# A change to a kernel

A Trainium2 kernel in Tile. Each change is traced through the code before it is run; then its result is given, and at the end why.

## The inputs

From the reference program:

~~~python
kernel_name = 'mk_gnn_resnorm_d4_gnn_r16_8f65f5'
~~~

The reference program's inputs, by name, type and shape:

~~~text
x: float32 [6250, 256]
src: int32 [106250]
dst: int32 [106250]
edge_type_16: int32 [106250]
edge_type_32: int32 [106250]
edge_weight1: float32 [106250, 1]
L0_gnn_W_l: float32 [256, 256]
L0_gnn_b_l: float32 [256]
L0_gnn_W_r: float32 [256, 256]
L0_gnn_gamma: float32 [256]
L0_gnn_beta: float32 [256]
L1_gnn_relvectors: float32 [16, 256]
L1_gnn_w_ih: float32 [768, 256]
L1_gnn_w_hh: float32 [768, 256]
L1_gnn_b_ih: float32 [768]
L1_gnn_b_hh: float32 [768]
L2_gnn_bases: float32 [8, 256, 256]
L2_gnn_w_comp: float32 [32, 8]
L3_gnn_W_qkv: float32 [256, 768]
L3_gnn_W_o: float32 [256, 256]
L3_gnn_ln1_g: float32 [256]
L3_gnn_ln1_b: float32 [256]
L3_gnn_W_i: float32 [256, 1024]
L3_gnn_W_out2: float32 [1024, 256]
L3_gnn_ln2_g: float32 [256]
L3_gnn_ln2_b: float32 [256]
~~~

## The kernel

This version passes the check below. Parts that the changes do not touch are left out, as marked.

~~~python
from contextlib import ExitStack
import numpy as np
import concourse.bass as bass
import concourse.tile as tile
from concourse import mybir
from concourse._compat import with_exitstack
F32 = mybir.dt.float32
F32R = mybir.dt.float32r
BF16 = mybir.dt.bfloat16
I32 = mybir.dt.int32
AF = mybir.ActivationFunctionType
ALU = mybir.AluOpType
# ... lines 13 to 16 left out
PSUM = bass.MemoryType.PSUM
DRAM = bass.MemoryType.DRAM
N, D, E = 6250, 256, 106250
NP = N + 128
K = 16
LB = 43
STEP = 128 * K - LB
G = -(-E // STEP)
# ... lines 25 to 29 left out
WD = WQ + LB + 128
NBAD = 10
# ... lines 32 to 34 left out
    return bass.AP(tensor=ap.tensor, offset=ap.offset, ap=[[0, p]] + [list(s) for s in ap.ap[1:]])
class _Gnn:
    def __init__(self, ctx, tc, a):
        self.ctx, self.tc, self.nc, self.a = ctx, tc, tc.nc, a
    def setup(self):
        nc, a = self.nc, self.a
        cp = self.cp = self.ctx.enter_context(self.tc.tile_pool(name="const", bufs=1))
        dp = self.ctx.enter_context(self.tc.tile_pool(name="dram", bufs=1, space=DRAM))
# ... lines 43 to 45 left out
        self.xq = dp.tile([NP, 4 * D], F32, name="xq")
        self.lanes = dp.tile([G, 4, 128], F32, name="lanes")
        self.pick = dp.tile([G * 4, 128, 2, 4, 128], BF16, name="pick")
# ... lines 49 to 57 left out
        self.slot = ep.tile([128, G, K], I32, name="slot")
# ... lines 59 to 67 left out
        self.ident = cp.tile([128, 128], F32, name="ident")
# ... lines 69 to 72 left out
        raw = cp.tile([128, G + 1], F32, name="raw")
# ... lines 74 to 80 left out
        with self.tc.tile_pool(name="setup", bufs=1) as sp:
# ... lines 82 to 86 left out
        self.w1 = xs.enter_context(self.tc.tile_pool(name="w1", bufs=1))
# ... lines 88 to 125 left out
        st = pool.tile([128, 6], F32, name="st")[0:n]
        nc.vector.bn_stats(st, y)
        mv = pool.tile([128, 2], F32, name="mv")[0:n]
# ... lines 129 to 142 left out
    def layer0(self, background):
# ... lines 144 to 146 left out
        with ExitStack() as ctx:
# ... lines 148 to 179 left out
                        S = sp.tile([128, 128], F32, name="S")
# ... lines 181 to 193 left out
                            pv = ps.tile([128, 2], F32, name="po")
                        S = sp.tile([128, 128], F32, name="S")
# ... lines 196 to 208 left out
                pt = ps.tile([128, 2, 128], F32, name="pt")
# ... lines 210 to 213 left out
                po = ps.tile([128, D], F32, name="po")
# ... lines 215 to 227 left out
                on = wk.tile([128, D], F32, name="on", bufs=2)
                nc.scalar.activation(on, ob, AF.Copy, scale=ss)
                pu = ps.tile([128, 2, 128], F32, name="pt")
# ... lines 231 to 244 left out
            with tc.tile_pool(name="ownp", bufs=1) as op:
# ... lines 246 to 255 left out
            A, B = (self.w1.tile([128, 2], F32, name=n) for n in "AB")
# ... lines 257 to 275 left out
        pt = ps.tile([128, 2, 128], F32, name="pt")[0:G, 0]
# ... lines 277 to 280 left out
    def close_up(self, pp):
# ... lines 282 to 284 left out
        with self.tc.tile_pool(name="close", bufs=1, side="right") as sp:
            for t in range(2):
                n = 4 * min(GB, G - GB * t)
                tile_ = lambda name, dt=I32, w=WD: sp.tile([4 * GB, w], dt, name=name)[0:n]
                def load(name, dt=I32, w=WD + 2):
                    v = tile_(name, dt, w)
                    nc.sync.dma_start(v, a[name][t, 0:n])
                    return v
# ... lines 293 to 306 left out
                sh, n1, m, P = tile_("sh"), tile_("n1", F32, WD + 1), tile_("m"), tile_("P")
# ... lines 308 to 325 left out
                W, A = src[:, 0:WD].bitcast(F32), sh
# ... lines 327 to 340 left out
                P = P[:, 0:WQ]
                def turned(out, v, add=None):
                    pt = pp.tile([128, 4, 128], F32, name="pt")[:, :, 0:n]
# ... lines 344 to 384 left out
        mv = pool.tile([128, 2, 2], F32, name="mvb")
# ... lines 386 to 397 left out
    def activate(self):
        nc, tc, a = self.nc, self.tc, self.a
        A, B = self.AB
# ... lines 401 to 404 left out
        with ExitStack() as ctx:
            pool = lambda n, b, **k: ctx.enter_context(tc.tile_pool(name=n, bufs=b, **k))
            wk, sm, ps = pool("l0k2", 3, reuse_waits="tile"), pool("l0m2", 6), pool("l0p2", 4, space=PSUM)
            ctx.enter_context(tc.manual_schedule(engines=ORDERED))
            xs, rT, pt, mv, hl, yn = self.residuals, {}, {}, {}, {}, {}
            def relu(q):
                rT[q] = wk.tile([128, 2, B3, 128], F32, name="rT")
                for h in range(2):
                    nc.scalar.activation(rT[q][:, h, 0:size(q)], outT[:, q * B3:q * B3 + size(q), h], AF.Relu,
                                         bias=B[:, h:h + 1], scale=A[:, h:h + 1])
# ... lines 415 to 421 left out
            def stats(q):
                mv[q] = sm.tile([128, B3, 2], F32, name="mvs")
                st = sm.tile([128, B3, 6], F32, name="st")
# ... lines 425 to 428 left out
            def root(q):
                nc.scalar.activation(mv[q][:, 0:size(q), 1], mv[q][:, 0:size(q), 1], AF.Sqrt, bias=self.eps(1e-5))
            def shift(q):
                n = size(q)
                nc.vector.reciprocal(mv[q][:, 0:n, 1], mv[q][:, 0:n, 1])
                nc.vector.scalar_tensor_tensor(mv[q][:, 0:n, 0], mv[q][:, 0:n, 0], -1.0, mv[q][:, 0:n, 1], ALU.mult, ALU.mult)
            def norm(q):
                n = size(q)
                nc.scalar.activation(yn[q][:, 0], pt[q][0][:, 0], AF.Identity,
                                     bias=mv[q][:, 0, 0:1], scale=mv[q][:, 0, 1:2])
# ... lines 439 to 443 left out
            def high(q):
                n = size(q)
                hl[q] = wk.tile([128, B3, 2, D], F32R, name="hl")
# ... lines 447 to 459 left out
    def weights1(self, ps):
        nc, tc, a = self.nc, self.tc, self.a
        wp = self.w1
# ... lines 463 to 469 left out
        with tc.tile_pool(name="l1b", bufs=1) as sp:
# ... lines 471 to 477 left out
            for c in range(3):
                pr = ps.tile([128, D], F32, name="po")[0:16]
# ... lines 480 to 488 left out
    def layer1(self):
        nc, tc, a = self.nc, self.tc, self.a
        load = self.weights2()
        with ExitStack() as ctx:
            pool = lambda n, b, **k: ctx.enter_context(tc.tile_pool(name=n, bufs=b, **k))
            wp, ps = pool("l1w", 1), pool("l1p", 1, space=PSUM)
# ... lines 495 to 501 left out
            sp, wk, sm, gp = pool("l1s", 24), pool("l1k", 2), pool("l1m", 4), pool("l1g", 20)
            ctx.enter_context(tc.manual_schedule(engines=ORDERED))
            chunks = [(g, j) for g in range(G) for j in range(OWN)]
            AHEAD = 10
            o, ready = {}, {}
            def fetch(g, j):
# ... lines 508 to 513 left out
                S = sp.tile([128, 128], F32R, name="S")
# ... lines 515 to 518 left out
            def add(g, j):
# ... lines 520 to 522 left out
                t, S, Sb = ready.pop((g, j))
# ... lines 524 to 531 left out
            def rows(g):
                nr = self.node0(g)
                hl = hls[g] = wk.tile([128, 2, D], F32, name="hl", bufs=3)
# ... lines 535 to 540 left out
            def gru(g):
# ... lines 542 to 550 left out
                pt = ps.tile([128, 4, 128], F32, name="pt")
# ... lines 552 to 589 left out
                st = sm.tile([128, 6], F32, name="st6")
                nc.vector.bn_stats(st, y)
                mv = sm.tile([128, 2], F32, name="mv")
# ... lines 593 to 602 left out
            load = load(wk)
# ... lines 604 to 620 left out
    def weights2(self):
        nc, tc, a = self.nc, self.tc, self.a
        st = self.stack2 = ExitStack()
        wp = st.enter_context(tc.tile_pool(name="w2", bufs=1, side="right"))
# ... lines 625 to 629 left out
        def load(pool):
            for b in range(8):
                self.split(pool, bases[:, :, b], a["bases"][b].rearrange("(h p) o -> p h o", p=128))
                yield
            for c in range(0, 3 * D, D):
                self.split(pool, Wqkv[:, :, :, c:c + D], a["Wqkv"].rearrange("(h p) o -> p h o", p=128)[:, :, c:c + D])
                yield
            nc.sync.dma_start(b2, _bc(a["ln2"][1:2]))
            wc = pool.tile([96, 8], F32, name="wc")
            for i in range(3):
                nc.sync.dma_start(wc[32 * i:32 * i + 32], a["wcomp"])
            for i in range(3):
                part = slice(32 * i, 32 * i + 32)
                nc.vector.tensor_copy(wc3[part], wc[part])
                for _ in range(i):
                    nc.vector.tensor_tensor(wc[part], wc[part], wc3[part], ALU.subtract)
                    nc.vector.tensor_copy(wc3[part], wc[part])
            yield
        return load
    def split(self, pool, out, src):
        nc = self.nc
        raw = pool.tile([128, 2, D], F32, name="raw", bufs=1)
        nc.sync.dma_start(raw, src)
        nc.scalar.copy(out[:, 0], raw)
        nc.vector.tensor_tensor(out[:, 1], raw, out[:, 0].bitcast(F32), ALU.subtract)
    def windows(self, pp):
# ... lines 656 to 658 left out
        with self.tc.tile_pool(name="winp", bufs=1) as sp:
# ... lines 660 to 663 left out
                pt = pp.tile([128, 4, 128], F32, name="pt").rearrange("p a b -> p (a b)")[:, 0:(g1 - g0) * K]
# ... lines 665 to 670 left out
    def slots(self, pp):
        nc = self.nc
        with self.tc.tile_pool(name="slotp", bufs=1, side="right") as sp:
# ... lines 674 to 677 left out
            ps = [pp.tile([128, 4, 128], F32, name="pt").rearrange("p a b -> p (a b)")[:, 0:n] for _ in range(2)]
# ... lines 679 to 693 left out
    def layer2(self):
        nc, tc, a = self.nc, self.tc, self.a
        load = self.weights3()
        with ExitStack() as ctx:
            pool = lambda n, b, **k: ctx.enter_context(tc.tile_pool(name=n, bufs=b, **k))
            wp, wk, sm = pool("l2w", 1), pool("l2k", 2), pool("l2m", 4)
            gp = pool("l2g", 13)
# ... lines 701 to 713 left out
            def at(step, rank, f, *args):
                plan.setdefault(step, []).append((rank, f, args))
            class Group:
# ... lines 717 to 816 left out
                def combine(o, q):
                    if q == 0:
                        o.po = ps.tile([128, D], F32, name="po")
# ... lines 820 to 822 left out
                def stats(o, i):
                    if i == 0:
                        o.y = wk.tile([128, D], F32, name="y")
                        nc.vector.scalar_tensor_tensor(o.y, o.po, 0.0, o.x, ALU.max, ALU.add)
                        o.st = sm.tile([128, 6], F32, name="st")
                        nc.vector.bn_stats(o.st, o.y)
                    elif i == 1:
                        o.mv = sm.tile([128, 2], F32, name="mv")
# ... lines 831 to 833 left out
                def norm(o):
# ... lines 835 to 837 left out
                    o.xq = wk.tile([128, 4, D], F32, name="xq")
                    nc.scalar.activation(o.xq[:, 0], o.y, AF.Identity, bias=mv[:, 0:1], scale=mv[:, 1:2])
                def turn(o):
                    o.pt = ps.tile([128, 2, 128], F32, name="pt")
# ... lines 842 to 854 left out
                def query(o, i):
                    if i == 0:
                        o.pq = ps.tile([128, D], F32, name="pt")
# ... lines 858 to 866 left out
                def store_xq(o):
                    nc.vector.tensor_tensor(o.qh[:, 1], o.pq, o.xq[:, 2], ALU.subtract)
                    nc.sync.dma_start(self_.xq[bass.ds(o.row, 128), :], o.xq.rearrange("p h d -> p (h d)"))
            self_ = self
            terms = [(h, b, i, j) for i, js in ((0, (0, 1)), (1, (0,))) for h in range(2) for b in range(8) for j in js]
            small = [(h, i, j) for i, j in ((0, 0), (0, 1), (1, 0)) for h in range(2)]
            groups = [Group(g) for g in range(G)]
            for i in range(8):
                at(OWN * (4 + i) + 11, 9, next, load, None)
# ... lines 876 to 878 left out
    def sort(self):
        nc, tc, a = self.nc, self.tc, self.a
        W = NSORT // 128
        with ExitStack() as ctx:
            pp = ctx.enter_context(tc.tile_pool(name="sortp", bufs=2, space=PSUM))
# ... lines 884 to 888 left out
            sp = ctx.enter_context(tc.tile_pool(name="sort", bufs=1, side="right"))
# ... lines 890 to 895 left out
            pi = sp.tile([128, 1], I32, name="pi")
            nc.gpsimd.iota(pi, pattern=[[0, 1]], base=0, channel_multiplier=1)
            bit = sp.tile([128, 7], I32, name="bit")
            for m in range(7):
                nc.vector.tensor_scalar(bit[:, m:m + 1], pi, m, 1, ALU.logical_shift_right, ALU.bitwise_and)
# ... lines 901 to 916 left out
            def transpose():
                for q in range(W // 512):
                    pt = pp.tile([128, 4, 128], F32, name="pt")
                    for i in range(4):
                        nc.tensor.transpose(pt[:, i], buf[cur][:, (4 * q + i) * 128:(4 * q + i + 1) * 128], self.ident)
                    nc.scalar.copy(buf[1 - cur][:, q * 512:(q + 1) * 512], pt.rearrange("p a b -> p (a b)"))
            for k in range(1, 18):
# ... lines 924 to 926 left out
                elif k < 10:
# ... lines 928 to 930 left out
                elif k == 10:
# ... lines 932 to 962 left out
    def by_source(self, buf, pp):
# ... lines 964 to 971 left out
        at = lambda off, ap: bass.AP(tensor=keys.tensor, offset=keys.offset + off, ap=ap)
        with tc.tile_pool(name="bysrc", bufs=1) as sp:
# ... lines 974 to 976 left out
            nk = sp.tile([128, G], I32, name="nk")
            nc.sync.dma_start(nk, at(LB, [[0, 128], [STEP, G]]))
# ... lines 979 to 986 left out
            nc.vector.tensor_scalar(nk, nk, 13, 0x1FFF, ALU.logical_shift_right, ALU.bitwise_and)
            n3 = self.n3 = cp.tile([128, G + 1], F32, name="n3")
            nc.vector.tensor_copy(n3[:, 0:G], nk)
# ... lines 990 to 993 left out
            nc.vector.tensor_tensor(rel, ef, n3[:, 0:G, None].to_broadcast([128, G, K]), ALU.subtract)
# ... lines 995 to 1004 left out
            for i, j in ((0, 0), (1, K - 1)):
                col = sp.tile([128, G], F32, name=f"col{i}")
                nc.vector.tensor_copy(col, rel[:, :, j])
                pt = pp.tile([128, 4, 128], F32, name="pt")[0:G, 0]
                nc.tensor.transpose(pt, col, self.ident)
                nc.scalar.copy(ft[:, i], pt)
# ... lines 1011 to 1027 left out
    def pickers(self, g, ps, wk):
        nc = self.nc
        sts = []
        for q in range(6):
            for i in range(4):
                c = 4 * q + i
                if c < K:
                    if i == 0:
                        sts.append(wk.tile([128, 2, 4, 128], BF16, name="st", bufs=6))
# ... lines 1037 to 1040 left out
            if q > 1:
                st, n4 = sts[q - 2], min(4, K - 4 * (q - 2))
                pS = ps.tile([128, 4, 128], BF16, name="pS")
                for i in range(n4):
                    nc.tensor.transpose(pS[:, i], st[:, 0, i], self.identb)
                nc.scalar.copy(st[:, 1, 0:n4], pS[:, 0:n4])
                nc.sync.dma_start(self.pick[g * 4 + q - 2][:, :, 0:n4], st[:, :, 0:n4])
            yield
    def weights3(self):
        nc, tc, a = self.nc, self.tc, self.a
        self.stack3 = ExitStack()
        wp = self.stack3.enter_context(tc.tile_pool(name="l3w", bufs=1))
        def load():
            Wo = wp.tile([128, 2, D], F32, name="Wo")
            nc.sync.dma_start(Wo, a["Wo"].rearrange("(h p) o -> p h o", p=128))
            ln1 = wp.tile([128, 2, 2], F32, name="ln1")
            nc.sync.dma_start(ln1, a["ln1"])
# ... lines 1058 to 1067 stand in the diff
                yield
            steps, carry = [], []
            for i in range(2):
                steps.append(wp.tile([128, 8 * K + 1], F32, name=f"steps{i}"))
# ... lines 1072 to 1091 stand in the diff
            ctx.enter_context(tc.manual_schedule(engines=ORDERED | {mybir.EngineType.Pool}))
            plan = {}
            def at(step, rank, f, *args):
# ... lines 1095 to 1101 stand in the diff
                        at(s + j * 4 // 5 + 33, 3, o.add, j)
                    for q in range(NQ):
# ... lines 1104 to 1110 stand in the diff
                        at(s + p, 2, o.query, p)
                        at(s + p + 2, 3, o.multiply, p)
                    at(s + 14, 6, o.limits)
                    at(s + 19, 1, o.scan)
                    at(s + 21, 1, o.up)
                    at(s + 23, 1, o.across)
                    at(s + 25, 6, o.back)
# ... lines 1118 to 1122 left out
                    at(s + 52, 4, o.project)
                    left = G - 1 - g
                    e = s + K * left
                    last = lambda n, *v: e + v[left] if left < len(v) else s + n
                    at(last(54, 53), 0, o.residual)
                    st = last(56, 53)
                    for i in range(2):
# ... lines 1130 to 1159 stand in the diff
                        o.row = nc.values_load(self_.n3i[0:1, g:g + 1], engines=SP, min_val=0, max_val=N,
                                               skip_runtime_bounds_check_because=CHECKED)
                        Q = wk.tile([128, 2, D], F32, name="Q", bufs=2)
                        nc.sync.dma_start(Q.rearrange("p h d -> p (h d)"), self_.xq[bass.ds(o.row, 128), 2 * D:])
                        o.Q = Q.bitcast(F32R)
                        o.s = wk.tile([128, 8, K], F32, name="s", bufs=3)
                    if j % 4 == 0:
# ... lines 1167 to 1176 stand in the diff
                    for j in range(p, min(p + 2, K)):
                        for h in range(2):
                            nc.tensor.matmul(pq[:, j - p], o.ST[j // 4][:, j % 4], o.Q[:, h], start=h == 0, stop=h == 1)
                def multiply(o, p):
                    q, n = p // 4, min(2, K - p)
                    if p % 4 == 0:
                        o.pr[q] = wk.tile([128, 4, D], F32, name="pr")
                    i = p % 4
                    nc.vector.tensor_tensor(o.pr[q][:, i:i + n], o.pq.pop(p)[:, 0:n], o.t[q][:, i:i + n, 0], ALU.mult)
                def reduce(o, q):
                    n = size(q)
# ... lines 1188 to 1194 stand in the diff
                                   self_.step[:, o.g, None, :].to_broadcast([128, 8, K]))
                def scan(o):
                    st, s = steps[o.g % 2], o.s
                    m1 = wk.tile([128, 8, K], F32, name="m1", bufs=1)
                    nc.vector.tensor_tensor_scan(flat(m1), st[:, 0:8 * K], flat(s), -BIG, ALU.add, ALU.max)
                    m = o.m = wk.tile([128, 8, K], F32, name="m")
                    nc.vector.tensor_tensor_scan(flat(m)[:, ::-1], st[:, 1:][:, ::-1], flat(m1)[:, ::-1], -BIG, ALU.add, ALU.max)
                def up(o):
                    pl = o.pl = ps.tile([128, 512], F32, name="pl")
                    nc.tensor.transpose(pl[0:8, 0:128], o.m[:, :, K - 1], self_.ident)
                    nc.tensor.transpose(pl[0:8, 128:256], o.m[:, :, 0], self_.ident)
                def across(o):
                    up = o.pl[0:8, 0:256].rearrange("p (i n) -> p i n", i=2)
                    ca, ln = carry[o.g % 2], o.ln
                    nc.vector.tensor_tensor(ca[:, 0, 1:128], up[:, 0, 0:127], ln[:, 0, 1:128], ALU.add)
                    nc.vector.tensor_tensor(ca[:, 1, 0:127], up[:, 1, 1:128], ln[:, 1, 0:127], ALU.add)
                    co = o.co = wk.tile([8, 2, 128], F32, name="co", bufs=1)
                    nc.vector.tensor_tensor_scan(co[:, 0], ln[:, 2], ca[:, 0], -BIG, ALU.add, ALU.max)
                    nc.vector.tensor_tensor_scan(co[:, 1][:, ::-1], ln[:, 3][:, ::-1], ca[:, 1][:, ::-1], -BIG, ALU.add, ALU.max)
                def back(o):
                    for i in range(2):
                        nc.tensor.transpose(o.pl[:, 256 + 8 * i:264 + 8 * i], o.co[:, i], self_.ident[0:8, 0:8])
                def weigh(o):
# ... lines 1218 to 1223 left out
                        nc.vector.tensor_tensor(m, m, mm[:, i], ALU.max)
                    nc.vector.tensor_tensor(s, s, m, ALU.subtract)
                def exp(o):
                    nc.scalar.activation(o.s, o.s, AF.Exp, scale=1.0 / 32.0 ** 0.5)
                    o.weights(0)
                def weights(o, q):
                    n = size(q)
# ... lines 1231 to 1240 stand in the diff
                    if q:
                        o.weights(q)
                    vw = o.vw[q]
                    w = o.s[:, :, 4 * q:4 * q + n].rearrange("p h j -> p j h")
                    e = nc.gpsimd if q == NQ - 1 else nc.vector
                    e.tensor_tensor(vw[:, 0:n, 0:D].rearrange("p j (h d) -> p j h d", h=8),
                                            o.t[q][:, 0:n, 1].rearrange("p j (h d) -> p j h d", h=8),
                                            w[:, :, :, None].to_broadcast([128, n, 8, 32]), ALU.mult)
                def add(o, j):
                    if j == 0:
                        o.pa = ps.tile([128, D + 8], F32, name="pa")
                    nc.tensor.matmul(o.pa, o.S[j // 4][:, j % 4], o.vw[j // 4][:, j % 4], start=j == 0, stop=j == K - 1)
                def divide(o, i):
                    if i == 0:
                        o.x = nk.tile([128, D], F32, name="x")
                        nc.sync.dma_start(o.x, self_.xq[bass.ds(o.row, 128), 0:D])
                        o.dn = sm.tile([128, 8], F32, name="dn")
                        nc.vector.tensor_scalar(o.dn, o.pa[:, D:], 1e-30, None, ALU.max)
                    elif i == 1:
                        nc.vector.reciprocal(o.dn, o.dn)
                    else:
                        o.att = nk.tile([128, D], F32, name="att")
                        nc.vector.tensor_tensor(heads(o.att), heads(o.pa[:, 0:D]), o.dn[:, :, None].to_broadcast([128, 8, 32]), ALU.mult)
                def turn_att(o):
                    pt = ps.tile([128, 2, 128], F32, name="pt")
                    for h in range(2):
                        nc.tensor.transpose(pt[:, h], o.att[:, h * 128:(h + 1) * 128], self_.ident)
                    o.T = nk.tile([128, 2, 128], F32, name="T")
                    nc.scalar.copy(o.T, pt)
                def project(o):
                    o.po = ps.tile([128, D], F32, name="pt")
                    for h in range(2):
                        nc.tensor.matmul(o.po, o.T[:, h], Wo[:, h], start=h == 0, stop=h == 1)
                def residual(o):
                    o.y = nk.tile([128, D], F32, name="y")
                    nc.vector.tensor_tensor(o.y, o.po, o.x, ALU.add)
                def stats(o, i):
                    if i == 0:
                        o.six = sm.tile([128, 6], F32, name="st6")
                        nc.vector.bn_stats(o.six, o.y)
                    else:
                        o.mv = sm.tile([128, 2], F32, name="mv", bufs=8)
                        nc.vector.bn_aggr(o.mv, o.six)
# ... lines 1284 to 1322 stand in the diff
                        nc.vector.scalar_tensor_tensor(v, v, mv[:, 0:1], g2, ALU.subtract, ALU.mult)
                    elif i == 1:
                        nc.vector.reciprocal(mv[:, 1:2], mv[:, 1:2])
                    else:
                        nc.vector.scalar_tensor_tensor(v, v, mv[:, 1:2], o.x, ALU.mult, ALU.add)
                def shift(o, i):
                    if i == 0:
                        return nc.vector.reciprocal(o.mv[:, 1:2], o.mv[:, 1:2])
                    nc.vector.scalar_tensor_tensor(o.mv[:, 0:1], o.mv[:, 0:1], -1.0, o.mv[:, 1:2], ALU.mult, ALU.mult)
# ... lines 1332 to 1337 stand in the diff
                for _, f, args in sorted(plan[step], key=lambda e: e[0]):
                    f(*args)
    def note(self, col, v, op=ALU.max):
        self.nc.vector.tensor_reduce(self.bad[0:v.shape[0], col:col + 1], v, AX.XY if len(v.shape) == 3 else AX.X, ALU.max)
    def check_destinations(self):
        nc, tc = self.nc, self.tc
        W = NSORT // 128
        with tc.tile_pool(name="chk", bufs=1) as sp:
# ... lines 1346 to 1351 left out
            nc.vector.tensor_tensor(t, d[:, 1:], d[:, 0:W], ALU.subtract)
# ... lines 1353 to 1367 left out
    def check_sources(self):
        nc, tc = self.nc, self.tc
        with tc.tile_pool(name="chk3", bufs=1) as sp:
            c = sp.tile([128, G], F32, name="c")
            nc.vector.tensor_tensor(c, self.n3[:, 1:], self.n3[:, 0:G], ALU.subtract)
# ... lines 1373 to 1377 left out
    def verdict(self):
        nc, tc = self.nc, self.tc
        with tc.tile_pool(name="ver", bufs=1) as sp, tc.tile_pool(name="verp", bufs=1, space=PSUM) as pp:
# ... lines 1381 to 1385 left out
            pr = pp.tile([1, NBAD], F32, name="pr")
            nc.tensor.transpose(pr, col, self.ident[0:NBAD, 0:NBAD])
            one = sp.tile([1, 1], F32, name="one")
            nc.vector.tensor_reduce(one, pr, AX.X, ALU.add)
# ... lines 1390 to 1392 left out
    def general(self):
# ... lines 1394 to 1399 left out
        with ExitStack() as ctx:
            pool = lambda n, b, **k: ctx.enter_context(tc.tile_pool(name=n, bufs=b, **k))
            wp, wk, ps = pool("gw", 1), pool("gk", 1), pool("gp", 1, space=PSUM)
# ... lines 1403 to 1408 left out
            idb = wp.tile([128, 128], F32, name="low")
            nc.vector.tensor_tensor(idb, self.iof, self.iop, ALU.is_lt)
            def load(name, src, shape, **k):
                t = wp.tile(shape, F32, name=name)
                nc.sync.dma_start(t, src)
                return t
            def fill(acc, v):
                w = acc.shape[1]
                z = wp.tile([128, w], F32, name=f"fill{w}")
                nc.vector.memset(z, v)
                with tc.For_i(0, TR, 128) as i:
                    nc.sync.dma_start(acc[bass.ds(i, 128), :], z)
            def chunk(i, key):
                e = wk.tile([128, 4], I32, name="e")
                nc.sync.dma_start(e, a["edges"][bass.ds(i, 128), :])
# ... lines 1424 to 1427 left out
                pt = ps.tile([128, 128], F32, name="pt")
                nc.tensor.transpose(pt, kb, self.ident)
                M = wk.tile([128, 128], F32, name="M")
# ... lines 1431 to 1435 left out
                nc.vector.tensor_tensor(r[:, 1:2], r[:, 1:2], kf, ALU.subtract)
                nc.vector.tensor_tensor(r[:, 1:2], r[:, 1:2], r[:, 0:1], ALU.mult)
                nc.vector.tensor_tensor(r[:, 1:2], r[:, 1:2], kf, ALU.add)
                row = wk.tile([128, 1], I32, name="row")
                nc.vector.tensor_copy(row, r[:, 1:2])
                return e, M, row
# ... lines 1442 to 1445 left out
            def combine(acc, row, M, v, op=ALU.add):
                w = v.shape[1]
                t = fetch(f"r{w}", acc, row, w)
# ... lines 1449 to 1455 left out
                put(acc, row, t)
            def put(acc, row, t):
                nc.gpsimd.indirect_dma_start(out=acc, out_offset=bass.IndirectOffsetOnAxis(ap=row, axis=0),
# ... lines 1459 to 1463 left out
            def rows(name, table, i, n, w):
                t = wk.tile([128, w], F32, name=name)
                nc.sync.dma_start(t[0:n], table[bass.ds(i, n), :])
                return t
            def turned(name, v, n):
                w = v.shape[1] // 128
                t = wk.tile([128, w, 128], F32, name=name)
                for h in range(w):
                    pt = ps.tile([128, 128], F32, name="pt")
                    nc.tensor.transpose(pt[:, 0:n], v[0:n, h * 128:(h + 1) * 128], self.ident[0:n, 0:n])
                    nc.vector.tensor_copy(t[:, h, 0:n], pt[:, 0:n])
                return t
            def product(out, terms, n):
                for i, (l, r) in enumerate(terms):
                    nc.tensor.matmul(out[0:n], l[:, 0:n], r, start=i == 0, stop=i == len(terms) - 1)
            def norm(y, n, eps):
                mv = self.norm_stats(wk, y[0:n], eps)
                nc.vector.tensor_scalar(y[0:n], y[0:n], mv[:, 0:1], mv[:, 1:2], ALU.subtract, ALU.mult)
# ... lines 1482 to 1484 left out
            with tc.For_i(0, EC, 128) as i:
                e, M, row = chunk(i, 1)
# ... lines 1487 to 1489 left out
                combine(accs[D + 1], row, M, v)
            Wl, Wr = load("gWl", w2(a["WlT"]), [128, 2, D]), load("gWr", w2(a["WrT"]), [128, 2, D])
            bl = load("gbl", _bc(a["bl"]), [128, D])
            gam, bet = load("ggam", _bc(a["bn"][0:1]), [128, D]), load("gbet", _bc(a["bn"][1:2]), [128, D])
            tot = wp.tile([128, 2, D], F32, name="gtot")
            nc.vector.memset(tot, 0.0)
            def sage(i, n):
# ... lines 1497 to 1500 left out
                nc.vector.reciprocal(d[0:n], d[0:n])
                nc.vector.tensor_scalar(g[0:n, 0:D], g[0:n, 0:D], d[0:n], None, ALU.mult)
                gT, xT = turned("gT", g[:, 0:D], n), turned("xT", x, n)
                po = ps.tile([128, D], F32, name="po")
                product(po, list(zip(two(gT), two(Wl))) + list(zip(two(xT), two(Wr))), n)
                o = wk.tile([128, D], F32, name="o")
                nc.vector.tensor_tensor(o[0:n], po[0:n], bl[0:n], ALU.add)
# ... lines 1508 to 1512 left out
                nc.vector.reciprocal(d[0:n], d[0:n])
                nc.vector.tensor_scalar(o[0:n], o[0:n], d[0:n], None, ALU.mult)
                nc.vector.tensor_tensor(tot[0:n, 0], tot[0:n, 0], o[0:n], ALU.add)
                nc.sync.dma_start(mid[bass.ds(i, n), :], o[0:n])
            blocks(sage)
            onem = wp.tile([128, 128], F32, name="onem")
            nc.vector.memset(onem, 1.0)
            mean = wp.tile([128, 2, D], F32, name="gmean")
            def total(j):
                po = ps.tile([128, D], F32, name="po")
                nc.tensor.matmul(po, onem, tot[:, j], start=True, stop=True)
                nc.vector.tensor_scalar(mean[:, j], po, 1.0 / N, None, ALU.mult)
            total(0)
            def spread(i, n):
                o = rows("o", mid, i, n, D)
                nc.vector.tensor_tensor(o[0:n], o[0:n], mean[0:n, 0], ALU.subtract)
# ... lines 1529 to 1547 left out
            with tc.For_i(0, EC, 128) as i:
                e, M, row = chunk(i, 1)
# ... lines 1550 to 1555 left out
            def gru(i, n):
# ... lines 1557 to 1561 left out
                for out, l, W, b in ((gi, rT, Wih, bih), (gh, hT, Whh, bhh)):
                    for c in range(3):
                        po = ps.tile([128, D], F32, name="po")
# ... lines 1565 to 1582 left out
            with tc.For_i(0, EC, 128) as i:
                e, M, row = chunk(i, 1)
# ... lines 1585 to 1594 left out
            def rgcn(i, n):
# ... lines 1596 to 1598 left out
                po = ps.tile([128, D], F32, name="po")
# ... lines 1600 to 1607 left out
                    pc = ps.tile([128, D], F32, name="po")
# ... lines 1609 to 1614 left out
            with tc.For_i(0, EC, 128) as i:
                e, M, row = chunk(i, 0)
# ... lines 1617 to 1628 left out
                    pt = ps.tile([128, 128], F32, name="pt")
# ... lines 1630 to 1635 left out
            with tc.For_i(0, EC, 128) as i:
                e, M, row = chunk(i, 0)
# ... lines 1638 to 1645 left out
            Wo, Wi = load("gWo", w2(a["Wo"]), [128, 2, D]), load("gWi", w2(a["Wi"]), [128, 2, 1024])
            Wu = load("gWu", w2(a["Wu"]), [128, 8, D])
            lns = [load(f"gln{i}", _bc(r), [128, D]) for i, r in enumerate(
                (a["lnr"][0:1], a["lnr"][1:2], a["ln2"][0:1], a["ln2"][1:2]))]
            def last(i, n):
                g = rows("g264", accs[D + 8], i, n, D + 8)
                x = rows("x", xs[2], i, n, D)
                d = wk.tile([128, 8], F32, name="s8")
                nc.vector.tensor_scalar(d[0:n], g[0:n, D:], 1e-30, None, ALU.max)
                nc.vector.reciprocal(d[0:n], d[0:n])
                o = wk.tile([128, D], F32, name="o")
                nc.vector.tensor_tensor(heads(o)[0:n], heads(g[:, 0:D])[0:n], d[0:n, :, None].to_broadcast([n, 8, 32]), ALU.mult)
                oT = turned("gT", o, n)
                po = ps.tile([128, D], F32, name="po")
                product(po, list(zip(two(oT), two(Wo))), n)
                p = wk.tile([128, D], F32, name="sq")
                nc.vector.tensor_tensor(p[0:n], po[0:n], x[0:n], ALU.add)
                norm(p, n, 1e-12)
                nc.vector.tensor_tensor(p[0:n], p[0:n], lns[0][0:n], ALU.mult)
                nc.vector.tensor_tensor(p[0:n], p[0:n], lns[1][0:n], ALU.add)
                pT = turned("xT", p, n)
                u = wk.tile([128, 1024], F32, name="u1024")
                for c in range(4):
                    pi = ps.tile([128, D], F32, name="po")
                    product(pi, [(pT[:, k], Wi[:, k, c * D:(c + 1) * D]) for k in range(2)], n)
                    nc.scalar.activation(u[0:n, c * D:(c + 1) * D], pi[0:n], AF.Gelu)
                uT = turned("zT", u, n)
                po = ps.tile([128, D], F32, name="po")
                product(po, list(zip(two(uT), two(Wu))), n)
                y = wk.tile([128, D], F32, name="y")
                nc.vector.tensor_tensor(y[0:n], po[0:n], p[0:n], ALU.add)
                norm(y, n, 1e-12)
                nc.vector.tensor_tensor(y[0:n], y[0:n], lns[2][0:n], ALU.mult)
                nc.vector.tensor_tensor(y[0:n], y[0:n], lns[3][0:n], ALU.add)
                nc.vector.tensor_tensor(y[0:n], y[0:n], x[0:n], ALU.add)
                norm(y, n, 1e-5)
                nc.sync.dma_start(a["out"][bass.ds(i, n), :], y[0:n])
# ... lines 1683 to 1740 left out
def _layout(x, src, dst, edge_type_16, edge_type_32, edge_weight1, **w):
    src, dst = np.asarray(src), np.asarray(dst)
    pick = STEP * np.arange(G)[:, None] + np.arange(128 * K)[None]
# ... lines 1744 to 1750 left out
        at = STEP * np.arange(2 * GB)[:, None] + (0 if same else WQ) * np.arange(4)[None]
# ... lines 1752 to 1806 left out
~~~

## The check

Each version is built for the chip and then run in the instruction-level simulator with its race detector on. The run must end, and the outputs must be finite and agree with the reference within bounds. A version can fail by a data race, a semaphore race, a deadlock, NaN or inf, wrong values, a read of memory that it has not written, or a refusal by the build. The simulator fills memory that was never written with NaN and refuses most reads of bytes that still belong to an earlier tile. Tile gives a tile its slot at its first write; tiles of one tag take their slots in the order in which the code first writes them, while other ready work may be reordered; a deadlock over slots is found when the kernel is built.

## Change 1, to the kernel above

~~~diff
--- before.py
+++ after.py
@@ -1058,10 +1058,6 @@
             g2 = wp.tile([128, D], F32, name="g2")
             nc.sync.dma_start(g2, _bc(a["ln2"][0:1]))
             yield
-            Wi = wp.tile([128, 2, 1024], F32, name="Wi")
-            for h in range(2):
-                nc.sync.dma_start(Wi[:, h], a["Wi"][128 * h:128 * h + 128])
-                yield
             Wu = wp.tile([128, 8, D], F32, name="Wu")
             for h in range(0, 8, 4):
                 nc.sync.dma_start(Wu[:, h:h + 4], a["Wu"].rearrange("(h p) o -> p h o", p=128)[:, h:h + 4])
@@ -1072,20 +1068,23 @@
                 nc.vector.memset(steps[i][:, 8 * K:], -BIG)
                 carry.append(wp.tile([8, 2, 128], F32, name=f"carry{i}"))
                 nc.vector.memset(carry[i], -BIG)
-            self.w3 = Wo, Wi, Wu, ln1, g2, steps, carry
+            self.w3 = Wo, Wu, ln1, g2, steps, carry
             yield
         return load()
     def layer3(self):
         nc, tc, a = self.nc, self.tc, self.a
         NQ = -(-K // 4)
-        AHEAD = 8
+        AHEAD = 6
+        PAIRED = (G - 5) // 2 * 2
         self.eps(1e-12)
         with ExitStack() as ctx:
             pool = lambda n, b, **k: ctx.enter_context(tc.tile_pool(name=n, bufs=b, reuse_waits="tile", **k))
-            wk, sm, nk = pool("l3k", 2), pool("l3m", 3), pool("l3n", 2)
-            gp = pool("l3g", 11)
+            wp, wk, sm, nk = pool("l3v", 1), pool("l3k", 2), pool("l3m", 3), pool("l3n", 2)
+            gp = pool("l3g", 10)
             ps = pool("l3p", 1, space=PSUM)
-            Wo, Wi, Wu, ln1, g2, steps, carry = self.w3
+            Wo, Wu, ln1, g2, steps, carry = self.w3
+            Wi = wp.tile([128, 2, 2, 1024], F32R, name="Wi")
+            small = [(h, i, j) for i, j in ((0, 0), (0, 1), (1, 0)) for h in range(2)]
             flat = lambda v: v.rearrange("p h j -> p (h j)")
             heads = lambda v: v.rearrange("p (h d) -> p h d", h=8)
             size = lambda q: min(4, K - 4 * q)
@@ -1095,7 +1094,7 @@
                 plan.setdefault(step, []).append((rank, f, args))
             class Group:
                 def __init__(o, g):
-                    o.g, o.t, o.st, o.ST, o.S, o.vw, o.pq, o.pr = g, {}, {}, {}, {}, {}, {}, {}
+                    o.g, o.t, o.st, o.ST, o.S, o.vw, o.pq, o.pr, o.u = g, {}, {}, {}, {}, {}, {}, {}, {}
                     s = K * g
                     for j in range(K):
                         at(s + j - AHEAD, 0, o.fetch, j)
@@ -1104,7 +1103,7 @@
                         at(s + 4 * q - 11, 0, o.sources, q)
                         at(s + 4 * q - 7, 5, o.turn, q)
                         at(s + 4 * q + 5, 4, o.reduce, q)
-                        at(s + 3 * q + 21, 5, o.pick, q)
+                        at(s + 3 * q + 22, 5, o.pick, q)
                         at(s + 3 * q + 27, 5, o.spread, q)
                         at(s + (31, 34, 36, 37)[q], 4, o.scale, q)
                     for p in range(0, K, 2):
@@ -1130,30 +1129,44 @@
                         at(st, 2 + i, o.stats, i)
                     at(last(60, 54), 7, o.root, 1e-12)
                     ce = last(64, 55)
-                    at(ce, 4.5, o.center, 0)
-                    at(ce + 1, 1, o.center, 1)
-                    at(last(66, 57), 4, o.turn_pre)
-                    wi, n = last(69, 59, 55), 4 if left < 2 else 2
-                    for c in range(0, 8, n):
-                        at(wi + c, 4, o.widen, c, n)
-                    na = last(75, 66, 60)
-                    for c in range(9):
-                        at(na + (c // 2 if left < 2 else c), 4, o.narrow, c)
-                    st = last(87, 72, 66, 52)
+                    for i in range(3):
+                        at(ce + (i > 1), (4.5, 4.7, 0)[i], o.center, i)
+                    at(last(67, 57), 4, o.turn_pre)
+                    if g < PAIRED and g % 2 == 0:
+                        late = 16
+                    elif g < PAIRED:
+                        late = 0
+                        at(s + 70, 2.5, o.split)
+                        at(s + 77, 4.2, o.keep)
+                        for c in range(8):
+                            at(s + 72 + 4 * c, 4, o.widen2, c)
+                        for n in range(16):
+                            at(s + 79 + n // 4 * 8 + (0, 1, 3, 4)[n % 4], 4.3, o.narrow2, n)
+                        at(s + 107, 5, o.copy2)
+                    else:
+                        late = 0
+                        wi, n = last(0, 59, 55, 38, 29, 20), 4 if left < 2 else 2
+                        for c in range(0, 8, n):
+                            at(wi + c, 4, o.widen, c, n)
+                        na = last(0, 66, 60, 45, 36, 28)
+                        for c in range(9):
+                            at(na + c // 2, 4, o.narrow, c)
+                    s += late
+                    st = last(108, 72, 66, 52, 42, 34)
                     for i in range(2):
-                        at(st, 3 * i, o.stats, i)
-                    at(last(92, 73, 73, 54), 7, o.root, 1e-12)
-                    se = last(99, 75, 75, 59, 49)
+                        at(st, 2.5 + 2.5 * i, o.stats, i)
+                    at(last(108, 73, 73, 54, 44, 44), 7, o.root, 1e-12)
+                    se = last(115, 75, 75, 59, 49, 48)
                     for i in range(3):
                         at(se, 2 + 1.5 * i, o.second, i)
-                    st = last(102, 76, 76, 60, 51)
+                    st = last(118, 76, 76, 60, 51, 50)
                     for i in range(2):
                         at(st, 2.5 + i, o.stats, i)
-                    at(last(108, 77, 77, 73, 54), 7, o.root, 1e-5)
-                    sh = last(112, 78, 78, 75, 58)
+                    at(last(124, 77, 77, 73, 54, 54), 7, o.root, 1e-5)
+                    sh = last(128, 78, 78, 75, 58, 58)
                     for i in range(2):
                         at(sh, 2.5 + 1.5 * i, o.shift, i)
-                    at(last(114, 79, 79, 76, 60), 6, o.store)
+                    at(last(130, 79, 79, 76, 60, 60), 6, o.store)
                 def fetch(o, j):
                     g, q = o.g, j // 4
                     if j == 0:
@@ -1167,10 +1180,10 @@
                         o.t[q] = gp.tile([128, 4, 2, D], F32, name="t")
                     self_.gather(o.t[q][:, j % 4].rearrange("p h d -> p (h d)"), self_.kv[0:N], self_.idx3[:, g, j:j + 1])
                 def sources(o, q):
-                    o.st[q] = wk.tile([128, 4, 128], BF16, name="st", bufs=3)
+                    o.st[q] = wk.tile([128, 4, 128], BF16, name="st")
                     nc.sync.dma_start(o.st[q][:, 0:size(q)], self_.pick[o.g * 4 + q][:, 1, 0:size(q)])
                 def turn(o, q):
-                    o.ST[q] = wk.tile([128, 4, 128], F32R, name="ST", bufs=4)
+                    o.ST[q] = wk.tile([128, 4, 128], F32R, name="ST", bufs=3)
                     nc.scalar.copy(o.ST[q][:, 0:size(q)], o.st[q][:, 0:size(q)])
                 def query(o, p):
                     pq = o.pq[p] = ps.tile([128, 2, D], F32, name="pq", bufs=3)
@@ -1188,7 +1201,7 @@
                     nc.vector.tensor_reduce(o.s[:, :, 4 * q:4 * q + n].rearrange("p h j -> p j h"),
                                             o.pr.pop(q)[:, 0:n].rearrange("p j (h d) -> p j h d", h=8), AX.X, ALU.add)
                 def limits(o):
-                    o.ln = wk.tile([8, 4, 128], F32, name="ln")
+                    o.ln = wk.tile([8, 4, 128], F32, name="ln", bufs=1)
                     src = self_.lanes[o.g]
                     nc.sync.dma_start(o.ln, bass.AP(tensor=src.tensor, offset=src.offset, ap=[[0, 8], [128, 4], [1, 128]]))
                     nc.scalar.copy(steps[o.g % 2][:, 0:8 * K].rearrange("p (h j) -> p h j", h=8),
@@ -1231,10 +1244,10 @@
                     vw = o.vw[q] = wk.tile([128, 4, D + 8], F32, name="vw", bufs=3)
                     nc.scalar.copy(vw[:, 0:n, D:], o.s[:, :, 4 * q:4 * q + n].rearrange("p h j -> p j h"))
                 def pick(o, q):
-                    o.st[q] = wk.tile([128, 4, 128], BF16, name="sb", bufs=3)
+                    o.st[q] = wk.tile([128, 4, 128], BF16, name="sb")
                     nc.sync.dma_start(o.st[q][:, 0:size(q)], self_.pick[o.g * 4 + q][:, 0, 0:size(q)])
                 def spread(o, q):
-                    o.S[q] = wk.tile([128, 4, 128], F32, name="S", bufs=4)
+                    o.S[q] = wk.tile([128, 4, 128], F32, name="S", bufs=3)
                     nc.scalar.copy(o.S[q][:, 0:size(q)], o.st[q][:, 0:size(q)])
                 def scale(o, q):
                     n = size(q)
@@ -1284,39 +1297,73 @@
                 def root(o, e):
                     nc.scalar.activation(o.mv[:, 1:2], o.mv[:, 1:2], AF.Sqrt, bias=self_.eps(e))
                 def center(o, i):
-                    if i == 0:
-                        return nc.vector.reciprocal(o.mv[:, 1:2], o.mv[:, 1:2])
-                    nc.vector.tensor_scalar(o.y, o.y, o.mv[:, 0:1], o.mv[:, 1:2], ALU.subtract, ALU.mult)
+                    if i < 2:
+                        return o.shift(i)
+                    nc.scalar.activation(o.y, o.y, AF.Identity, bias=o.mv[:, 0:1], scale=o.mv[:, 1:2])
                 def turn_pre(o):
-                    pre = o.pre = nk.tile([128, 2, 128], F32, name="pre")
+                    n = o.g % 2 if o.g < PAIRED else 0
+                    if n:
+                        o.pre, o.hl = groups[o.g - 1].pre, groups[o.g - 1].hl
+                    else:
+                        o.pre = nk.tile([128, 2, 2, 128], F32, name="pre")
+                        if o.g < PAIRED:
+                            o.hl = nk.tile([128, 2, 2, 2, 128], F32R, name="hl")
                     pt = ps.tile([128, 512], F32, name="pl")[:, 0:256].rearrange("p (h n) -> p h n", h=2)
                     for h in range(2):
                         nc.tensor.transpose(pt[:, h], o.y[:, h * 128:(h + 1) * 128], self_.ident)
                     for h in range(2):
-                        nc.scalar.activation(pre[:, h], pt[:, h], AF.Identity, bias=ln1[:, h, 1:2], scale=ln1[:, h, 0:1])
+                        nc.scalar.activation(o.pre[:, h, n], pt[:, h], AF.Identity, bias=ln1[:, h, 1:2], scale=ln1[:, h, 0:1])
+                    if o.g < PAIRED:
+                        nc.scalar.copy(o.hl[:, 0, :, n], o.pre[:, :, n])
+                def split(o):
+                    nc.vector.tensor_tensor(o.hl[:, 1], o.pre, o.hl[:, 0].bitcast(F32), ALU.subtract)
+                def keep(o):
+                    o.pu = ps.tile([128, 2, D], F32, name="pu")
+                    for n in range(2):
+                        for h in range(2):
+                            nc.tensor.matmul(o.pu[:, n, h * 128:(h + 1) * 128], o.pre[:, h, n], self_.ident,
+                                             start=n + h == 0, stop=False)
+                def widen2(o, c):
+                    if c % 2 == 0:
+                        o.pi = ps.tile([128, 2, D], F32, name="pi")
+                    for k, (h, i, j) in enumerate(small):
+                        nc.tensor.matmul(o.pi[:, c % 2], Wi[:, i, h, c * 128:(c + 1) * 128],
+                                         o.hl[:, j, h].rearrange("p g n -> p (g n)"), start=k == 0, stop=k == 5)
+                    if c % 2:
+                        o.u[c // 2] = nk.tile([128, 2, D], F32, name="u", bufs=3)
+                        nc.scalar.activation(o.u[c // 2], o.pi, AF.Gelu)
+                def narrow2(o, n):
+                    c, i = n // 2, n % 2
+                    nc.tensor.matmul(o.pu[:, i], o.u[c // 2][:, c % 2, i * 128:(i + 1) * 128], Wu[:, c], start=False, stop=n == 15)
+                def copy2(o):
+                    y = nk.tile([128, 2, D], F32, name="yb")
+                    nc.scalar.copy(y, o.pu)
+                    for p, i in ((groups[o.g - 1], 0), (o, 1)):
+                        p.y = y[:, i]
+                        p.load_x()
+                def load_x(o):
+                    o.x = nk.tile([128, D], F32, name="xb", bufs=3)
+                    nc.sync.dma_start(o.x, self_.xq[bass.ds(o.row, 128), D:2 * D])
                 def widen(o, c, n):
-                    if c == 0:
-                        o.u = nk.tile([128, 8, 128], F32, name="u")
-                    if n == 2:
-                        pi = ps.tile([128, 2, 128], F32, name="pi")
-                    else:
-                        pi = ps.tile([128, 2, D], F32, name="pq", bufs=3).rearrange("p i (j n) -> p (i j) n", j=2)
+                    if c % 4 == 0:
+                        o.u[c // 4] = nk.tile([128, 2, D], F32, name="u", bufs=3).rearrange("p i (j n) -> p (i j) n", j=2)
+                    pi = ps.tile([128, 2, D], F32, name="pi" if n == 2 else "pq", bufs=1 if n == 2 else 3)
+                    pi = pi.rearrange("p i (j n) -> p (i j) n", j=2)[:, 0:n]
                     for i in range(n):
                         for h in range(2):
-                            nc.tensor.matmul(pi[:, i], Wi[:, h, (c + i) * 128:(c + i + 1) * 128], o.pre[:, h],
+                            nc.tensor.matmul(pi[:, i], self_.Wi[:, h, (c + i) * 128:(c + i + 1) * 128], o.pre[:, h, 0],
                                              start=h == 0, stop=h == 1)
-                    nc.scalar.activation(o.u[:, c:c + n], pi, AF.Gelu)
+                    nc.scalar.activation(o.u[c // 4][:, c % 4:c % 4 + n], pi, AF.Gelu)
                 def narrow(o, c):
                     if c == 0:
-                        o.po = ps.tile([128, D], F32, name="pu")
+                        o.po = ps.tile([128, 2, D], F32, name="pu")[:, 0]
                     if c < 8:
-                        return nc.tensor.matmul(o.po, o.u[:, c], Wu[:, c], start=c == 0, stop=False)
+                        return nc.tensor.matmul(o.po, o.u[c // 4][:, c % 4], Wu[:, c], start=c == 0, stop=False)
                     for h in range(2):
-                        nc.tensor.matmul(o.po[:, h * 128:(h + 1) * 128], o.pre[:, h], self_.ident, start=False, stop=h == 1)
-                    o.y = nk.tile([128, D], F32, name="y2", bufs=3)
+                        nc.tensor.matmul(o.po[:, h * 128:(h + 1) * 128], o.pre[:, h, 0], self_.ident, start=False, stop=h == 1)
+                    o.y = gp.tile([128, 4, 2, D], F32, name="t")[:, 0, 0]
                     nc.scalar.copy(o.y, o.po)
-                    o.x = nk.tile([128, D], F32, name="xb")
-                    nc.sync.dma_start(o.x, self_.xq[bass.ds(o.row, 128), D:2 * D])
+                    o.load_x()
                 def second(o, i):
                     v, mv = o.y, o.mv
                     if i == 0:
@@ -1332,6 +1379,20 @@
                 def store(o):
                     nc.scalar.activation(o.y, o.y, AF.Identity, bias=o.mv[:, 0:1], scale=o.mv[:, 1:2])
                     nc.sync.dma_start(a["out"][bass.ds(o.row, 128), :], o.y)
+            def load(i):
+                self_.raw = nk.tile([128, 2, D], F32, name="u", bufs=3).rearrange("p i n -> p (i n)")
+                nc.sync.dma_start(self_.raw, a["Wi"][128 * (i // 2):128 * (i // 2) + 128, i % 2 * 512:i % 2 * 512 + 512])
+            def parts(i):
+                to = lambda j: Wi[:, j, i // 2, i % 2 * 512:i % 2 * 512 + 512]
+                nc.scalar.copy(to(0), self_.raw)
+                nc.vector.tensor_tensor(to(1), self_.raw, to(0).bitcast(F32), ALU.subtract)
+            def whole():
+                self_.Wi = gp.tile([128, 4, 2, D], F32, name="t").rearrange("p i j n -> p (i j n)").rearrange("p (h n) -> p h n", h=2)
+                nc.sync.dma_start(self_.Wi, a["Wi"].rearrange("(h p) n -> p h n", p=128))
+            for i in range(4):
+                at(40 + 8 * i, 0, load, i)
+                at(46 + 8 * i, 4, parts, i)
+            at(K * (G - 1) + 5, 0, whole)
             self_ = self
             groups = [Group(g) for g in range(G)]
             for step in sorted(plan):
~~~

### Trace

1. The diff, hunk by hunk.
 - `weights3`: the F32 `Wi` (8192 B) leaves pool `l3w`, and two yields go with it.
 - `layer3` head: `AHEAD` 8 to 6, `PAIRED`, pool `l3v` with a 16384 B F32R `Wi`, and `gp` 11 to 10 slots.
 - Schedule: `pick` one step later; `center` in three parts; pair steps `split`, `keep`, `widen2`, `narrow2`, `copy2`; new tail steps.
 - Slots: `st` and `sb` 3 to 2, `ST` and `S` 4 to 3, `ln` 2 to 1.
 - Bodies: `pre` and `hl` hold two groups; `u` is [128,2,D] with 3 slots; `pi` and `pu` become full banks; `yb` is new, `xb` has 3 slots, and the tail `y` lives in a `t` slot.
 - Loaders: `load`, `parts`, `whole`.

2. Constants. STEP = 2048-43 = 2005, and 106250/2005 rounds up to G = 53. PAIRED = 48, so groups 48 to 52 (left 4 to 0) go singly. Every `last` that only the tail reaches has five tail values, for left 0 to 4, so `last(0, ...)` never falls through to `s+0`. `e` is fixed before `s += late`, and the lambda reads the updated `s`. Group 46 (s=736, late 16) therefore runs its stats at 860, as group 47 does (752+108). `copy2` is at 859. The alignment holds.

3. Loader of the split Wi. `load(i)` runs at 40, 48, 56, 64 and `parts(i)` at 46, 54, 62, 70. `self_.raw` is replaced only after its `parts`. Four calls fill both j for h = i//2 and each 512-column half. The first reader is `widen2` of group 1 at 16+72 = 88. Raw uses tag `u`, first claimed by a pair at step 88 or later. All bytes are written before the first read.

4. Pair input. The even group's `turn_pre` at s_e+67 equals s_o+51 and writes `pre[:, h, 0]` and `hl[:, 0, :, 0]`; the odd one at s_o+67 writes n=1 through `groups[o.g - 1].pre`. `split` at s_o+70 reads both halves and writes `hl[:, 1]`. Shapes are [128,2,2,128] throughout. `pre` is last read by `keep` at s_o+77, and the slot returns two allocations later. `hl` is last read at s_o+100, while the second next allocation is at s_o+115. In the tail, `pre` is allocated at 835, 851, 867, 883, 889; 867 reuses group 48's, last read by `narrow` c=8 at 864. No slot is claimed early.

5. Do the start flags lose a sum in `pu`? `keep` has `start=n + h == 0`. The Trainium skill's PSUM page says `first_mm` clears the bits of the whole 2 KiB bank in the written quadrants, and a matmul without it overwrites where a bit is clear. The tile is exactly one bank with M=128, so the other three `keep` blocks overwrite and `narrow2` with `start=False` adds. `stop=n == 15` is set only on a matmul into i=1, but the same page says `last_mm` has no effect on hardware. In `pi`, the start of odd c clears the bits of `pi[:, 0]`, whose six products are complete; data stays. The sums are right.

6. Operand arithmetic. `widen2` contracts Wi hi/lo (i) with hl hi/lo (j) over (0,0), (0,1), (1,0), giving [128 inner, 256 nodes]. Both operands are F32R and were written through F32R outputs. `narrow2` uses `u[c // 2][:, c % 2, i * 128:...]` against `Wu[:, c]`, giving group i's 256 features. `keep` adds `pre` transposed. This equals the old `narrow` for each group.

7. Pair timing. Gelus at s+76, 84, 92, 100 precede `narrow2` at 79-83, 87-91, 95-99, 103-107. `copy2` at 107 rank 5 follows n=15 at rank 4.3. The next `keep` is at s+109, the next `pi` at s+104. Three `u` slots suffice: a fourth allocation always follows the last read of the first.

8. Boundary from pairs to singles. At step 852 both `widen2` c=7 of group 47 and `widen` c=0 of group 48 have rank 4; the sort is stable and group 47 was inserted first, so its Gelu on `pi` precedes the new `pi`. For `pu`, `copy2` is at 859 and `narrow` c=0 at 860. The `u` allocation at 852 reuses group 47's u[1], last read at 843; 856 reuses u[2], last read 851; 861 reuses u[3], last read 859. At 891 group 51's second half and group 52's first take slots last read at 879 and 880 or earlier. No later reader stands behind a claim.

9. `t` with ten slots. Allocation 4g+q reuses 4g+q-10. For q=0 to 3 the claims are at s-6, s-2, s+2, s+6; the old tiles' last `scale` is at s-12, s-11, s-1, s+2. `whole` at 837 is index 211 and reuses group 50 q=1, read last at 834; group 52 q=3 at 838 reuses one read last at 836. The tail `y` tiles at 864, 872, 881, 896, 902 reuse tiles finished by 853. `whole` lands before `widen` at 852. No cycle.

10. Smaller tags.
 - `st`: `sources` q+2 at s+4q-3 follows `turn` q at s+4q-7.
 - `ST`: the fourth claim at s+4q+5 follows the last `query` at s+4q+2.
 - `sb`: the claim at 3q+28 follows `spread` at 3q+27.
 - `S`: last adds are at 35, 38, 41, 45, claims at 36, 43, 46, 49.
 - `ln`: `limits` at s+14 follows the previous `across` at s+7; `weigh` is left out but must precede `scale` at s+31, with the next `limits` at s+30, so its timing is not fully visible. No printed line makes it read `ln`.

11. `mv`, `xb`, `yb`. In steady state six `mv` are claimed per 32 steps, and the longest life is 12 steps, against eight slots. Tail claims: 840, 856, 860 twice, 866, 870 twice, 872, 874, 882, 883, 884, 885, 892, 898, 904, 908 twice. Each ninth follows the old last read, such as 885 after 880 and 892 after 882. `xb` at 872 and 881 reuses tiles read at 867. `yb` lives from 107 to 130 with two slots. Nothing blocks.

12. `center`. `shift(0)` forms the reciprocal, `shift(1)` forms -mean*rstd, then Identity with scale and bias gives (y-mean)*rstd one step later, before `turn_pre`. `pl` is taken at s+67, phase 3, before `up` at phase 5. Equivalent to the removed Vector line.

13. PSUM banks: `pq` 3, plus `pl`, `pa`, `pt`, `pi`, `pu`, makes 8. The two grown tiles still fit one bank each, which is legal.

14. SBUF per partition in layer 3: +16384 (Wi) -8192 (old Wi) -8192 (`t`) -1024 -1024 (`st`, `sb`) -2048 -2048 (`ST`, `S`) -2048 (`ln`) +2048 (`pre`) +8192 (`hl`) -2048 (`u`) +4096 (`yb`) -3072 (`y2`) +1024 (`xb`) = +2048 B. The total rests on left-out const tiles and cannot be formed. Layer 2 drops 8 KiB.

15. `o.row` now lives from s-6 to s+146, about ten groups at once, against about eight. The Trainium skill does not give a register count, so this stays open.

16. Weighing. No ordering, slot or value fault was found. The riskiest new access is `narrow2` adding into `pu` on top of `keep`, closed by `start=n + h == 0` over one full bank. What remains is the unseen space margin (+2 KiB) and SP registers. The forecast is a pass.

Verdict before the run: it passes the check (chance of passing: 77 in 100).

### Result

The version passed the check.

## Why change 1 passed

A near version deadlocked:

~~~text
DeadlockException: Deadlock detected!
Tile xb_55572 (needed by I-55573, InstDMACopy from kernel.py::1346) is waiting for a slot of tag 'xb' (without tag= or offset=, a tile's tag is its name) of pool 'l3n' (bufs=3); all of that tag's slots are held by xb_55408, xb_55410, xb_55460.
Tile pu_55412 (needed by I-55413, InstMatmult from kernel.py::1361) is waiting for a slot of tag 'pu' (without tag= or offset=, a tile's tag is its name) of pool 'l3p' (bufs=1); all of that tag's slots are held by pu_54990.
[cut]
~~~

From that version to this one:

~~~diff
--- before.py
+++ after.py
@@ -1142,6 +1142,6 @@
                             at(s + 72 + 4 * c, 4, o.widen2, c)
                         for n in range(16):
-                            at(s + 80 + n // 4 * 8 + (0, 1, 3, 4)[n % 4], 4.3, o.narrow2, n)
-                        at(s + 107, 4, o.copy2)
+                            at(s + 79 + n // 4 * 8 + (0, 1, 3, 4)[n % 4], 4.3, o.narrow2, n)
+                        at(s + 107, 5, o.copy2)
                     else:
                         late = 0
@@ -1149,9 +1149,9 @@
                         for c in range(0, 8, n):
                             at(wi + c, 4, o.widen, c, n)
-                        na = last(0, 66, 60, 45, 36, 27)
+                        na = last(0, 66, 60, 45, 36, 28)
                         for c in range(9):
                             at(na + c // 2, 4, o.narrow, c)
                     s += late
-                    st = last(108, 72, 66, 52, 42, 33)
+                    st = last(108, 72, 66, 52, 42, 34)
                     for i in range(2):
                         at(st, 2.5 + 2.5 * i, o.stats, i)
~~~

The deciding place is the handover of the one `pu` slot from pair 46/47 to group 48. Group 47 has s = 752, so `at(s + 79 + n // 4 * 8 + ...)` puts `narrow2` n=14 at 858 and n=15 at 859, rank 4.3. `copy2` follows at 859, rank 5. Group 48 has e = 768+64 = 832, and the `28` in `na` starts `narrow` at 860. The old tile's last matmul and its copy are thus written before the next claim.

In the near version n=14 falls at 859 and n=15 at 860. `copy2` at 859 has rank 4, and `27` puts `narrow` c=0 at 859, rank 4 too. The sort is stable, so `narrow` follows `copy2` and precedes n=14 and n=15. The ids agree: xb_55408 and xb_55410 are the two `load_x` of `copy2`, and pu_55412 comes next, held up by pu_54990. That slot is free only after matmuls that stand behind the waiting one on the same engine, which `manual_schedule` keeps in order if `ORDERED`, whose definition is left out, holds that engine. The rule comes from the check's slot text and the message. The `xb` wait is likely a consequence: its three tiles belong to groups 46, 47 and, likely, 48.

That `copy2` also read `pu` before its last two products, in every pair; the resulting values were not run.

On a chip. No chip run of this version is shown, and a pass in the simulator leaves that open.

The trace in hindsight. Steps 7 and 8 decided it: n=15 and `copy2` at 107 in that order, then "copy2 is at 859 and `narrow` c=0 at 860". Step 16 named the accumulation onto `keep` as the riskiest access, whereas the near version shows the tight spot was the `pu` handover, which step 8 had closed. The pass settles the doubts of steps 14 and 15: the +2048 B fit, and the longer life of `o.row` was accepted. Step 10 on `ln` rested on the left-out body and schedule of `weigh`.

To carry over. When a single-slot PSUM tile passes from one schedule to another, compute step and rank of the old tile's last write and read and of the new tile's first write at the seam, since one step or rank can put the claim ahead of a matmul the old tile still needs.
